# A change to a kernel

A Trainium2 kernel in raw Bass. Each change is traced through the code before it is run; then its result is given, and at the end why.

## The inputs

The reference program's inputs, by name, type and shape:

~~~text
x: float32 [16, 64, 256]
ctx_2048: float32 [16, 64, 256]
L0_xattn_wq: float32 [256, 256]
L0_xattn_bq: float32 [256]
L0_xattn_wkv: float32 [512, 256]
L0_xattn_bkv: float32 [512]
L0_xattn_wp: float32 [256, 256]
L0_xattn_bp: float32 [256]
L0_ffn_gate_weight: float32 [8, 256]
L0_ffn_gate_w: float32 [8, 176, 256]
L0_ffn_up_w: float32 [8, 176, 256]
L0_ffn_down_w: float32 [8, 256, 176]
L0_ffn_sh_gate_w: float32 [352, 256]
L0_ffn_sh_up_w: float32 [352, 256]
L0_ffn_sh_down_w: float32 [256, 352]
L1_xattn_Wq: float32 [256, 2048]
L1_xattn_Wk: float32 [256, 2048]
L1_xattn_Wv: float32 [256, 2048]
L1_xattn_Wo: float32 [2048, 256]
L1_ffn_W: float32 [256, 256]
L1_ffn_b: float32 [256]
L1_ffn_lora_A: float32 [8, 16, 256]
L1_ffn_lora_B: float32 [8, 256, 16]
L1_ffn_gate_w: float32 [8, 256]
L1_ffn_gate_b: float32 [8]
L2_xattn_Wh: float32 [2, 128, 128]
L2_xattn_wg_w: float32 [256, 256]
L2_xattn_wo_w: float32 [256, 256]
L2_xattn_gn_gamma: float32 [256]
L2_xattn_gn_beta: float32 [256]
L2_ffn_Wg: float32 [256, 8]
L2_ffn_W1: float32 [8, 256, 704]
L2_ffn_W3: float32 [8, 256, 704]
L2_ffn_W2: float32 [8, 704, 256]
L3_ffn_W_q: float32 [256, 128]
L3_ffn_keys: float32 [2, 64, 64]
L3_ffn_down_embed: float32 [512, 256]
L3_ffn_up_embed: float32 [512, 256]
L3_ffn_gate_w: float32 [256, 1024]
L3_ffn_up_w: float32 [256, 1024]
L3_ffn_down_w: float32 [1024, 256]
~~~

## The kernel

This version passes the check below. Parts that the changes do not touch are left out, as marked.

~~~python
import itertools
from contextlib import ExitStack, contextmanager
import concourse.bass as bass
import numpy as np
from concourse import mybir
F32 = mybir.dt.float32
I32 = mybir.dt.int32
U32 = mybir.dt.uint32
ALU = mybir.AluOpType
ACT = mybir.ActivationFunctionType
AX = mybir.AxisListType
P = 128
T = 1024
D = 256
KB = D // P
NT = T // P
# ... lines 17 to 54 left out
class Core:
# ... lines 56 to 69 left out
    def count_masks(self, n):
        self.masks_made += n
        return self.masks_made - n
# ... lines 73 to 79 left out
    def take(self, *dims, dt=F32, rows=P):
        n = int(np.prod(dims))
        assert self.at + n <= self.width, (self.at, n, self.width)
        ap = self.buf[0:rows, self.at:self.at + n]
        self.at += n
        if dt != F32:
            ap = ap.bitcast(dt)
        if len(dims) > 1:
            names = "abcde"[:len(dims)]
            ap = ap.rearrange(f"p ({' '.join(names)}) -> p {' '.join(names)}",
                              **{c: d for c, d in zip(names[1:], dims[1:])})
        return ap
# ... lines 92 to 94 left out
def shared(nc, ctx, dram):
    k = Core(nc, ctx, dram)
    k.X = k.sb("X", [P, NT, D])
# ... lines 98 to 107 left out
    k.ident = k.sb("ident", [P, P])
# ... lines 109 to 116 left out
    k.half = k.sb("half", [P, NT])
# ... lines 118 to 122 left out
    k.bank = k.ctx.enter_context(nc.psum_tensor("bank", [P, 8, 512], F32))
    k.big = k.sb("big", [P, 38200])
# ... lines 125 to 133 left out
    k.masks = k.sem("masks")
# ... lines 135 to 142 left out
def constants(k):
    def pool(e):
        e.memset(k.ident[:, :], 0.0).then_inc(k.const, 1)
# ... lines 146 to 154 left out
        e.memset(k.half[:, :], -0.5).then_inc(k.const, 1)
# ... lines 156 to 159 left out
        e.affine_select(out=k.ident[:, :], in_=k.ident[:, :], compare_op=ALU.not_equal, fill=1.0,
# ... lines 161 to 202 left out
def ln_rstd_pool(e, k, at, p):
    e.wait_ge(k.ln_var, at + 1)
    e.tensor_tensor(k.rstd[at % NT][:, :], k.ve[at % NT][:, :], k.half[:, 0:1], ALU.pow).then_inc(k.ln_rstd, 1)
def ln_rstd_tiles_pool(e, k, at0, t0, t1):
    e.wait_ge(k.ln_var, at0 + t1)
    e.tensor_tensor(k.rstd_all[:, t0:t1], k.ve_all[:, t0:t1], k.half[:, t0:t1], ALU.pow).then_inc(k.ln_rstd, t1 - t0)
# ... lines 209 to 237 left out
def ln_turn_pe(e, k, at, p, b):
    e.wait_ge(k.ln_out, at + 1)
    e.wait_ge(k.xt_sb, at + 1)
    for kb in range(KB):
        ins = e.transpose(k.bank[:, b, kb * P:(kb + 1) * P], k.xs[p][:, kb * P:(kb + 1) * P],
                          k.ident[:, :])
    ins.then_inc(k.xt_ps, 1)
def ln_copy_act(e, k, at, dst, b):
    e.wait_ge(k.xt_ps, at + 1 + CREDIT)
    e.copy(dst, k.bank[:, b, 0:D].rearrange("p (k m) -> p k m", k=KB)).then_inc(k.xt_sb, 1)
def qdq_dve(e, ch, src, dst, s3, scaled=True):
    am, s, rs = s3[:, 0:1], s3[:, 1:2], s3[:, 2:3]
    ch.step(e.tensor_reduce(am, src, AX.X, ALU.max, apply_absolute_value=True))
# ... lines 251 to 259 left out
        ins = e.matmul(out, a, b, start=start and n == 0, stop=stop and n == len(pairs) - 1)
    return ins
def attention_qdq(k, l):
    H, HD = 16, 16
# ... lines 264 to 266 left out
    A = Arena(k.arena_buf, 16200)
# ... lines 268 to 280 left out
    mx, ri = [A.take(H) for _ in (0, 1)], [A.take(H) for _ in (0, 1)]
# ... lines 282 to 286 left out
    S = {n: k.sem("a0_" + n) for n in per_tile + ("wq_ld", "wk_ld", "wp_ld", "w_dq", "w_ps", "w_sb", "hd", "p_sb",
                                                 "pt_ps", "pt_sb")}
# ... lines 289 to 291 left out
    masks0 = k.count_masks(12)
    TO, K, SC, V, O = 0, 1, 2, 6, 7
    def half(c):
# ... lines 295 to 307 left out
    def pool(e):
        e.memset(unround, -ROUND).then_inc(k.masks, 1)
        e.memset(head, 1.0).then_inc(k.masks, 1)
        e.wait_ge(k.masks, masks0 + 2)
        e.affine_select(out=head, in_=head, compare_op=ALU.is_ge, fill=0.0, base=0,
                        pattern=[[-HD, RG * 2]], channel_multiplier=1).then_inc(k.masks, 1)
        e.wait_ge(k.masks, masks0 + 3)
        e.affine_select(out=head, in_=head, compare_op=ALU.is_ge, fill=0.0, base=HD - 1,
                        pattern=[[HD, RG * 2]], channel_multiplier=-1).then_inc(k.masks, 1)
        ln_rstd_pool(e, k, at0, 0)
        e.memset(vbd[0], 0.0).then_inc(k.masks, 1)
        e.memset(vbd[1], 0.0).then_inc(k.masks, 1)
        ln_rstd_pool(e, k, at0 + 1, 1)
        ones = [vbd[p].rearrange("p b h c d -> p (b h) c d")[:, :, :, HD] for p in (0, 1)]
        e.wait_ge(k.masks, masks0 + 6)
        e.memset(ones[0], 1.0).then_inc(k.masks, 1)
        e.memset(ones[1], 1.0).then_inc(k.masks, 1)
        e.wait_ge(k.masks, masks0 + 8)
        for p in (0, 1):
            e.affine_select(out=ones[p], in_=ones[p], compare_op=ALU.is_ge, fill=0.0, base=0,
                            pattern=[[0, H], [-SEQ, 2]], channel_multiplier=1).then_inc(k.masks, 1)
        e.wait_ge(k.masks, masks0 + 10)
        for p in (0, 1):
            e.affine_select(out=ones[p], in_=ones[p], compare_op=ALU.is_ge, fill=0.0, base=SEQ - 1,
                            pattern=[[0, H], [SEQ, 2]], channel_multiplier=-1).then_inc(k.masks, 1)
# ... lines 333 to 363 left out
    def dve(e):
# ... lines 365 to 377 left out
        def maxima(t):
            p = t % 2
            e.wait_ge(S["s_ps"], t + 1)
            s = k.bank[:, SC:SC + RG, 0:4 * SEQ].rearrange("p r (h m) -> p r h m", m=SEQ)
            m = mx[p].rearrange("p (r h) -> p r h", r=RG)
            ch.step(e.tensor_reduce(m, s, AX.X, ALU.max))
            e.tensor_tensor(pr[p], s, bc(m, 3, SEQ), ALU.subtract).then_inc(S["d_sb"], 1)
# ... lines 385 to 397 left out
        front = k.front.get(1)
# ... lines 399 to 403 left out
        e.wait_ge(k.masks, masks0 + 4)
# ... lines 405 to 413 left out
        for i in range(NT):
            maxima(i)
# ... lines 416 to 443 left out
    def act(e):
        def weights(w, b):
            e.wait_ge(S["w_ps"], w + 1)
            turned = k.bank[:, b, :].rearrange("p (k m) -> p k m", k=KB)
            if w == 0:
                e.wait_ge(k.masks, masks0 + 1)
                e.activation(wT[w], turned, ACT.Identity, bias=unround).then_inc(S["w_sb"], 1)
            else:
                e.copy(wT[w], turned).then_inc(S["w_sb"], 1)
# ... lines 453 to 477 left out
        def turned(t):
            for n in (0, 1):
                e.wait_ge(S["pt_ps"], 2 * t + n + 1)
                e.copy(pT[t % 2][:, 4 * n:4 * n + 4], k.bank[:, SC + n, :].rearrange("p (h m) -> p h m", m=P))\
                    .then_inc(S["pt_sb"], 1)
        def values(t):
            e.wait_ge(S["v_ps"], t + 1)
            e.wait_ge(k.masks, masks0 + 12)
            if t >= 2:
                e.wait_ge(S["o_ps"], t - 1)
            for c in (0, 1):
                ins = e.copy(vbd[t % 2][half(c), :, :, c, 0:HD],
                             k.bank[half(c), V, 0:D].rearrange("p (b h d) -> p b h d", b=2, d=HD))
# ... lines 491 to 514 left out
        front = k.front.get(1)
# ... lines 516 to 521 left out
    def pe(e):
        bank = k.bank
        def weights(w, b):
            e.wait_ge(S["w_dq"], 2 * w + 2)
            for ob in range(KB):
                for kb in range(KB):
                    ins = e.transpose(bank[:, b, kb * D + ob * P:kb * D + (ob + 1) * P],
                                      wn[w][:, ob, kb * P:(kb + 1) * P], k.ident[:, :])
            ins.then_inc(S["w_ps"], 1)
        def turn(t):
# ... lines 532 to 534 left out
            for kb in range(KB):
                ins = e.transpose(bank[:, TO, kb * P:(kb + 1) * P], k.xs[t % 2][:, kb * P:(kb + 1) * P], k.ident[:, :])
# ... lines 537 to 550 left out
        def values(t):
# ... lines 552 to 555 left out
            for b in (0, 1):
                for kb in range(KB):
                    for c in (0, 1):
                        ins = e.matmul(bank[half(c), V, b * P:(b + 1) * P],
# ... lines 560 to 562 left out
        def scores(t):
# ... lines 564 to 567 left out
            for kb in range(KB):
                for b in (0, 1):
                    for r in range(RG):
                        q = slice(r * R, (r + 1) * R)
                        ins = e.matmul(bank[half(b), SC + r, kb * P:(kb + 1) * P], qT[t % 2][q, kb, half(b)],
                                       kbd[t % 2][q, kb, b].rearrange("p j m -> p (j m)"), start=True, stop=True)
            ins.then_inc(S["s_ps"], 1)
        def turned(t):
            for n in (0, 1):
                e.wait_ge(S["p_sb"], 2 * t + n + 1)
                for i in range(4):
                    ins = e.transpose(bank[:, SC + n, i * P:(i + 1) * P],
                                      pr[t % 2][:, 2 * n + i // 2, 2 * (i % 2):2 * (i % 2) + 2]
                                      .rearrange("p j m -> p (j m)"), k.ident[:, :])
                ins.then_inc(S["pt_ps"], 1)
        def outputs(t):
# ... lines 584 to 587 left out
            for i in range(HP):
                h = 4 * (i % 2) + i // 2
                for b in (0, 1):
                    ins = e.matmul(bank[half(b), O, h * 2 * (HD + 1):(h + 1) * 2 * (HD + 1)], pT[t % 2][:, i, half(b)],
                                   vbd[t % 2][:, b, h].rearrange("p c d -> p (c d)"), start=True, stop=True)
            ins.then_inc(S["o_ps"], 1)
        def out_rows(t):
            e.wait_ge(S["o_sb"], t + 1)
            e.wait_ge(S["q_sb"], min(t + 3, NT))
            for kb in range(KB):
                ins = e.transpose(bank[:, TO, kb * P:(kb + 1) * P], os[t % 2][:, kb * P:(kb + 1) * P], k.ident[:, :])
# ... lines 599 to 636 left out
        front = k.front.get(1)
# ... lines 638 to 659 left out
MOE_SEMS = ("gate_ld", "wts", "xn_st", "lg_ps", "mx", "ex", "mk", "cnt", "hot", "inv_ps", "inv_sb", "inv_t", "inv", "eid",
            "xg0", "xg1", "xg2", "xg3", "xgt_ps", "xgt_sb", "gu_ps", "hs", "h_sb", "ht_ps", "ht_act",
            "y_ps", "y_sb", "y_st0", "y_st1", "ga0", "ga1", "back0", "back1", "back2", "back3", "dv0", "dv1", "sh_ps", "sh_s", "sh_u", "sh_h", "shy_ps", "shy")
def experts(k, l, F, row, base, shared_expert, prefix):
# ... lines 664 to 679 left out
    A = Arena(k.big[:, low:3384], 3384 - low)
# ... lines 681 to 693 left out
    A = Arena(k.big[:, low:3384], 3384 - low)
# ... lines 695 to 702 left out
        A = Arena(k.big[:, 3384:16200], 16200 - 3384)
# ... lines 704 to 722 left out
        S = {n: k.sem("m_" + n) for n in MOE_SEMS}
        k.moe, k.moe_at = S, {n: 0 for n in MOE_SEMS}
    S, start = dict(k.moe), dict(k.moe_at)
# ... lines 726 to 728 left out
    ends = dict(gate_ld=16 * (1 + 4 * shared_expert), wts=16 * (1 + LAG) * E, xn_st=16 * (NT + 1 - LAG), lg_ps=NT, mx=1, ex=1, mk=1, cnt=1,
# ... lines 730 to 747 left out
    def after(e, name, n):
        e.wait_ge(S[name], start[name] + n)
    def tell(ins, name, n=1):
# ... lines 751 to 793 left out
    def pool(e):
# ... lines 795 to 825 left out
        for t in range(NT):
            if t >= 2:
                e.wait_ge(k.x_tile, done0 + t - 1)
            if t == NT - 1 and k.front.get(2):
# ... lines 830 to 833 left out
    def dve(e):
# ... lines 835 to 848 left out
        tell(e.tensor_tensor(LG, lg, bc(mxr, 2, E), ALU.subtract), "mx")
# ... lines 850 to 945 left out
        for t in range(NT):
            combine(t)
            if shared_expert and k.front.get(2):
                k.front[2]["stats"](e, t)
                for n in {5: (0, 1), 6: (2, 3), 7: (4, 5, 6, 7)}.get(t, ()):
                    k.front[2]["norm"](e, n)
    def rows_in(e, t):
# ... lines 953 to 956 left out
        e.copy(dst, k.bank[:, TURN[t % 2], 0:D].rearrange("p (k m) -> p k m", k=KB)).then_inc(k.xt_sb, 1)
    def turn_x(e, t):
        e.wait_ge(k.ln_out, at0 + t + 1)
        e.wait_ge(k.xt_sb, at0 + t + 1)
        for kb in range(KB):
            ins = e.transpose(k.bank[:, TURN[t % 2], kb * P:(kb + 1) * P], XN[:, t, kb * P:(kb + 1) * P], k.ident[:, :])
# ... lines 963 to 984 left out
    def act(e):
        for t in range(ahead, NT):
            rows_in(e, t)
        def shared(n):
# ... lines 989 to 993 left out
            tell(e.copy(sh[0:m, n // 3, n % 3], k.bank[0:m, b + 1, :]), "sh_u")
        after(e, "mx", 1)
# ... lines 996 to 999 left out
        def rows(s):
# ... lines 1001 to 1003 left out
            tell(e.copy(xgT[s % 2], k.bank[:, XT[s % 2], 0:D].rearrange("p (k m) -> p k m", k=KB)), "xgt_sb")
# ... lines 1005 to 1014 left out
        def turned(s):
# ... lines 1016 to 1018 left out
            tell(e.copy(hT[s % 2][0:row], k.bank[0:row, HT[s % 2], 0:NB * P].rearrange("p (b m) -> p b m", m=P)), "ht_act")
# ... lines 1020 to 1036 left out
    def pe(e):
        bank = k.bank
# ... lines 1039 to 1081 left out
        tell(e.transpose(bank[:, INV, P:P + TILES], invT[0:TILES], k.ident[0:TILES, 0:TILES]), "inv_t")
# ... lines 1083 to 1087 left out
        def turn(s):
# ... lines 1089 to 1091 left out
            for kb in range(KB):
                ins = e.transpose(bank[:, XT[s % 2], kb * P:(kb + 1) * P], xg[:, s % RING, kb * P:(kb + 1) * P], k.ident[:, :])
# ... lines 1094 to 1120 left out
        def turn_h(s):
# ... lines 1122 to 1124 left out
            for b in range(NB):
                ins = e.transpose(bank[0:row, HT[s % 2], b * P:(b + 1) * P], hh[:, b * row:(b + 1) * row], k.ident[:, :])
# ... lines 1127 to 1160 left out
def attention_wide(k, l):
    H, HD = 16, 128
# ... lines 1163 to 1165 left out
    A = Arena(k.arena_buf, 16200)
# ... lines 1167 to 1176 left out
    mx, sm, ri = A.take(NT), A.take(NT), A.take(NT)
    assert A.at <= 8000
    A = Arena(k.big[:, 8000:16200], 8200)
    kT = [A.take(T) for _ in range(FIRST)]
    v = A.take(FIRST, NT, HD)
    S = {n: k.sem("a2_" + n) for n in
         ("w0", "w1", "w2", "w3", "o0", "o1", "f_ps", "f_sb", "s_ps", "d_sb", "p_sb", "pb", "qk_ps", "qk_sb", "v_ps", "v_sb", "pt_ps",
          "pt_dve", "wo_ps", "wo_sb", "c_ps", "c_sb")}
# ... lines 1185 to 1188 left out
    QK0, VB, CB, SB_, TB = 0, 2, 4, 6, 7
# ... lines 1190 to 1235 left out
    def front_turn(e, t):
        e.wait_ge(k.ln_out, at0 + t + 1)
        e.wait_ge(k.xt_sb, at0 + CREDIT + max(t // 2 * 2 - 2, 0))
        for kb in range(KB):
            ins = e.transpose(k.bank[:, QK0 + t // 2 % 2, t % 2 * D + kb * P:t % 2 * D + (kb + 1) * P],
                              XS[:, t, kb * P:(kb + 1) * P], k.ident[:, :])
        ins.then_inc(k.xt_ps, 1)
    def front_rows(e, t):
        e.wait_ge(k.xt_ps, at0 + t + 2 + CREDIT)
        e.copy(k.XNT[:, :, t * P:(t + 2) * P].rearrange("p k (q m) -> p q k m", q=2),
# ... lines 1246 to 1251 left out
    def dve(e):
        ch = k.chain(e, "dve")
        e.sem_inc(S["wo_sb"], 2)
        def v_copy(h):
            if value_steps(h) is None:
                return
            pair, half, n = value_steps(h)
            s = 2 * (pair % 2)
            e.wait_ge(S["v_ps"], n + 1)
            e.tensor_copy(v[:, s:s + 2, 4 * half:4 * half + 4],
                          k.bank[:, VB:VB + 2, :].rearrange("p b (t i d) -> p i (b t) d", i=2, d=HD)).then_inc(S["v_sb"], 1)
        def softmax(h):
            e.wait_ge(S["s_ps"], h + 1)
            s = k.bank[:, SB_, :].rearrange("p (t m) -> p t m", m=SEQ)
            ch.step(e.tensor_reduce(mx, s, AX.X, ALU.max))
            e.tensor_tensor(s_sb, s, bc(mx, 2, SEQ), ALU.subtract).then_inc(S["d_sb"], 1)
# ... lines 1268 to 1297 left out
    def act_first(e):
        for n in range(2 * FIRST):
# ... lines 1300 to 1304 left out
            if n % 2 == 0:
                ins = e.copy(kT[n // 2], b.rearrange("p b n -> p (b n)"))
            else:
                ins = e.copy(v[:, :, n - 1:n + 1], b.rearrange("p b (h d) -> p h b d", d=HD))
# ... lines 1309 to 1311 left out
    def act(e):
        def qk_copy(h):
            for n in range(2 if h < FIRST else 4):
# ... lines 1315 to 1317 left out
                else:
                    ins = e.copy(kT[h % FIRST][:, (n - 2) * HALF:(n - 1) * HALF], k.bank[:, QK0 + n % 2, :])
# ... lines 1320 to 1323 left out
        def rest(h):
            e.wait_ge(S["c_ps"], h + 1)
            e.copy(cT.rearrange("p (t b m) -> p b t m", b=2, m=SEQ),
# ... lines 1327 to 1357 left out
    def pe(e):
        bank = k.bank
# ... lines 1360 to 1371 left out
        def values(pair, half, n):
            e.wait_ge(vsem[pair % 2], vsem_at[pair % 2] + 16 * (pair // 2 + 1))
            if n > 0:
                e.wait_ge(S["v_sb"], n)
            for i in range(4):
                t = 4 * half + i
                ins = mm(e, bank[:, VB + i // 2, (i % 2) * 2 * HD:(i % 2 + 1) * 2 * HD],
                         [(k.CTXT[:, kb, t * P:(t + 1) * P], wv[pair % 2][:, kb]) for kb in range(KB)])
# ... lines 1380 to 1389 left out
        def turn_p(h):
# ... lines 1391 to 1393 left out
            for i in range(NT // 2):
                ins = e.transpose(bank[:, TB, i * P:(i + 1) * P], pb[:, 2 * i:2 * i + 2].rearrange("p t m -> p (t m)"),
                                  k.ident[:, :])
# ... lines 1397 to 1445 left out
def lora_mixture(k, l):
    E, R = EXPERTS, 16
    at0, done0 = 8 * l, LOADED + 8 * l
    A = Arena(k.big[:, 0:3500], 3500)
# ... lines 1450 to 1461 left out
    S = {n: k.sem("l3_" + n) for n in ("ld", "xa_ps", "xa_sb", "shift", "exp", "xw", "at_ps", "at_sb", "y_ps", "x_pre")}
# ... lines 1463 to 1504 left out
    def act(e):
        def rows(t):
            ln_copy_act(e, k, at0 + t, k.xT[t % 2][:, :, :], TURN + t % 2)
        def first(t):
            e.wait_ge(S["xa_ps"], t + 1)
            e.copy(XA[:, t], k.bank[:, XAB + t % 2, 0:E + E * R]).then_inc(S["xa_sb"], 1)
# ... lines 1511 to 1517 left out
        for t in range(NT):
            e.wait_ge(kv["kv_ps"], t + 1)
            e.copy(kv["K"][:, t].rearrange("p h m -> p (h m)"), k.bank[:, XAB + t % 2, 0:2 * P])
            e.copy(kv["V"][:, t], k.bank[:, XAB + t % 2, 2 * P:2 * P + D]).then_inc(kv["kv_sb"], 1)
        for t in range(NT):
# ... lines 1523 to 1525 left out
            e.copy(xaT[t % 2], k.bank[:, TURN + t % 2, 0:P]).then_inc(S["at_sb"], 1)
    def pe(e):
        bank = k.bank
# ... lines 1529 to 1548 left out
        def turn_a(t):
# ... lines 1550 to 1552 left out
            e.transpose(bank[:, TURN + t % 2, 0:P], XA[:, t, E:E + E * R], k.ident[:, :]).then_inc(S["at_ps"], 1)
# ... lines 1554 to 1572 left out
def retention_buffers(k):
    W = Arena(k.late[:, 4100:6900], 2800)
    H, HD = 2, 128
# ... lines 1576 to 1581 left out
def retention(k, l):
    H, HD = 2, 128
# ... lines 1584 to 1587 left out
    A, B = Arena(k.big[:, 0:5688], 5688), Arena(k.late[:, 96:2048], 1952)
# ... lines 1589 to 1594 left out
    masks0 = k.count_masks(1)
    S = {n: k.sem("r4_" + n) for n in ("q_ps", "q_sb", "wr", "wg", "s_ps", "abd", "o_ps", "var", "root", "yn", "yt_ps",
                                       "yt_sb", "y_ps")}
    QG, SB_, TURN, O, Y = 0, 3, 4, 0, 6
    g = k.dram
    def half(c):
# ... lines 1601 to 1605 left out
    def pool(e):
# ... lines 1607 to 1610 left out
        e.memset(abd, 0.0).then_inc(k.masks, 1)
# ... lines 1612 to 1618 left out
        for t in range(NT):
            e.wait_ge(S["var"], t + 1)
            e.tensor_tensor(k.rstd[t % 2][:, :], k.ve[t % 2][:, :], k.half[:, 0:1], ALU.pow).then_inc(S["root"], 1)
    def dve(e):
# ... lines 1623 to 1630 left out
        e.wait_ge(k.masks, masks0 + 1)
# ... lines 1632 to 1663 left out
    def act(e):
        def rows(t):
            ln_copy_act(e, k, at0 + t, k.xT[t % 2][:, :, :], TURN + t % 2)
        def queries(t):
# ... lines 1668 to 1671 left out
            e.copy(qs[t % 2], k.bank[:, QG + t % 2, 0:2 * P].rearrange("p (h m) -> p h m", h=H)).then_inc(S["q_sb"], 1)
# ... lines 1673 to 1677 left out
            queries(t)
        for t in range(NT):
            e.wait_ge(S["yt_ps"], t + 1)
            if t >= 2:
                e.wait_ge(S["y_ps"], t - 1)
            e.copy(yT[t % 2], k.bank[:, TURN + t % 2, 0:D].rearrange("p (k m) -> p k m", k=KB)).then_inc(S["yt_sb"], 1)
    def pe(e):
        bank = k.bank
        def turn(t):
            ln_turn_pe(e, k, at0 + t, t % 2, TURN + t % 2)
        def queries(t):
            e.wait_ge(k.xt_sb, at0 + t + 1 + CREDIT)
            if t >= 2:
                e.wait_ge(S["wr"], t - 1)
            for h in range(H):
                e.matmul(bank[:, QG + t % 2, h * P:(h + 1) * P], wh[:, h], k.xT[t % 2][:, h], start=True, stop=True)
            mm(e, bank[:, QG + t % 2, 2 * P:2 * P + D], [(k.xT[t % 2][:, kb], wg[:, kb]) for kb in range(KB)])\
                .then_inc(S["q_ps"], 1)
        def scores(t):
            e.wait_ge(S["q_sb"], t + 1)
            for h in range(H):
                for b in (0, 1):
                    for c in (0, 1):
                        ins = e.matmul(bank[half(c), SB_, h * SEQ:(h + 1) * SEQ], K[:, t, h, half(b)], qs[t % 2][:, h, half(b)],
                                       start=False, stop=False, skip_group_check=True)
            ins.then_inc(S["s_ps"], 1)
        def outs(t):
            if t >= 3:
                e.wait_ge(S["yn"], t - 2)
            for h in range(H):
                ins = e.matmul(bank[:, O + t % 3, h * P:(h + 1) * P], abd[:, h].rearrange("p b s -> p (b s)"),
                               V[:, t, h * P:(h + 1) * P], start=True, stop=True)
            ins.then_inc(S["o_ps"], 1)
        def turn_y(t):
            e.wait_ge(S["yn"], t + 1)
            if t >= 2:
                e.wait_ge(S["yt_sb"], t - 1)
            for kb in range(KB):
                ins = e.transpose(bank[:, TURN + t % 2, kb * P:(kb + 1) * P], yn[t % 2][:, kb * P:(kb + 1) * P], k.ident[:, :])
            ins.then_inc(S["yt_ps"], 1)
        def project(t):
            e.wait_ge(S["yt_sb"], t + 1)
            if t >= 2:
                e.wait_ge(k.x_tile, done0 + t - 1)
            mm(e, bank[:, Y + t % 2, 0:D], [(yT[t % 2][:, kb], wo[:, kb]) for kb in range(KB)]).then_inc(S["y_ps"], 1)
        e.wait_ge(r4["kv_sb"], NT)
        SS = bank[:, SB_, 0:H * SEQ]
        e.matmul(SS, k.zeros[:, 0:P], k.zeros[:, 0:H * SEQ], start=True, stop=False, skip_group_check=True)
        turn(0)
        for t in range(NT):
            if t + 1 < NT:
                turn(t + 1)
            queries(t)
            if t > 0:
                scores(t - 1)
        scores(NT - 1)
        e.matmul(SS, k.zeros[:, 0:P], k.zeros[:, 0:H * SEQ], start=False, stop=True, skip_group_check=True)\
            .then_inc(S["s_ps"], 1)
        e.wait_ge(S["abd"], 1)
        e.wait_ge(S["wr"], NT)
        for t in range(3):
            outs(t)
        for t in range(NT):
            turn_y(t)
            if t + 3 < NT:
                outs(t + 3)
            project(t)
    return dict(sp=sp, pool=pool, dve=dve, act=act, pe=pe)
def decay_masks(heads, n):
    gam = np.float32(1.0) - np.float32(2.0) ** (np.float32(-5.0) - np.arange(heads, dtype=np.float32))
    idx = np.arange(n, dtype=np.float32)
    expo = idx[None, :] - idx[:, None]
    d = np.where(expo[None] <= 0, gam[:, None, None].astype(np.float64) ** expo[None], 0.0)
    d = d / np.sqrt(d.sum(axis=-1))[:, None, :]
    return d.astype(np.float32).transpose(2, 0, 1)
def feature_attention(k, l):
    G = 8
    J = 4
    R = 32
    RG = P // R
# ... lines 1758 to 1767 stand in the diff
    at0, done0 = 8 * l, LOADED + 8 * l
    masks0 = k.count_masks(10)
    A, B = Arena(k.big[:, 3384:16200], 16200 - 3384), Arena(k.late, 8800)
    cr, sel = A.take(NT, 2, D), A.take(4, P)
    tm = [A.take(J, D) for _ in (0, 1)]
    xm = [B.take(J, D) for _ in (0, 1)]
    cm = [B.take(J, D) for _ in (0, 1)]
    nm = [A.take(2, P) for _ in (0, 1)]
    nT = [A.take(D) for _ in (0, 1)]
    cv = [A.take(KB, GT, R) for _ in (0, 1)]
    pt = [B.take(RG, 2, D) for _ in (0, 1)]
    vs, od = A.take(2 * D), A.take(2 * D)
    rec, tmp = A.take(D), A.take(D)
    names = ("ld", "cm", "xm", "cv", "s_ps", "mx", "nt_ps", "nm", "t_ps", "ex", "v_ps", "vs", "o_ps", "od", "v_sb")
    S, start = k.again(names)
    for n in ("tm", "less", "sel"):
        S[n], start[n] = k.sem("f6_" + n), 0
    k.f6_out, k.f6_out_at = S["od"], start["od"] + NT
    if l >= 6:
        k.front[6] = {}
    y_ps, y_all = k.moe["y_ps"], k.moe_at["y_ps"]
    def ready(e):
        e.wait_ge(y_ps, y_all)
# ... lines 1791 to 1809 stand in the diff
        return b if u < LAST else SBK + SBN - 1
    def strips(pair):
        return (0, 1) if pair == A_ else (2, 3)
    def sp_first(e):
        e.wait_ge(k.moe["y_ps"], k.moe_at["y_ps"] - TILES + NT)
        e.dma_start(cr, k.dram["f6_keys"]).then_inc(S["ld"], 16)
        e.wait_ge(k.moe["y_ps"], k.moe_at["y_ps"] - TILES + 2 * NT)
        e.dma_start(sel, k.dram["f6_tables"]).then_inc(S["sel"], 16)
    def pool(e):
        def keys(t):
            if t >= 2:
                after(e, "s_ps", STEPS * UNITS * (t - 1))
            e.tensor_tensor(cm[t % 2].rearrange("p (v j) d -> p v j d", j=2), bc(cr[:, t], 2, 2),
                            bc(k.strip8[:, :].rearrange("p (v j) -> p v j", j=2), 3, D), ALU.mult).then_inc(S["cm"], 1)
        def queries(t):
            e.wait_ge(k.ln_out, at0 + t + 1)
            if t >= 2:
                after(e, "t_ps", 2 * UNITS * (t - 1))
            e.tensor_tensor(xm[t % 2], bc(k.xs[t % 2][:, :], 1, J), bc(k.strip8[:, :], 2, D), ALU.mult)\
                .then_inc(S["xm"], 1)
        def less(t):
            after(e, "xm", t + 1)
            for jp in (0, 1):
                after(e, "tm", 2 * t + jp + 1)
                both = xm[t % 2][:, 2 * jp:2 * jp + 2]
                e.tensor_tensor(both, both, tm[t % 2][:, 2 * jp:2 * jp + 2], ALU.add).then_inc(S["less"], 1)
        def places(p):
            return cv[p].rearrange("p k (h j) c -> p (k h) j c", j=2)
        def values(t):
            if t >= 2:
                after(e, "v_ps", UNITS * (t - 1))
            for kb in range(KB):
                src = k.CTXT[:, kb, t * P:(t + 1) * P].rearrange("p (h j c) -> p h j c", j=2, c=G)
                for j in (0, 1):
                    ins = e.tensor_copy(places(t % 2)[:, kb * G:(kb + 1) * G, j, 2 * G * j:2 * G * j + G], src[:, :, j])
            ins.then_inc(S["cv"], 1)
        for p in (0, 1):
            e.memset(nm[p], 0.0).then_inc(k.masks, 1)
        after(e, "ld", 16)
        keys(0)
        ln_rstd_pool(e, k, at0, 0)
        ln_rstd_pool(e, k, at0 + 1, 1)
        queries(0)
        keys(1)
        queries(1)
        for p in (0, 1):
            for j in (0, 1):
                e.memset(places(p)[:, :, j, 2 * G * (1 - j):2 * G * (2 - j)], 0.0).then_inc(k.masks, 1)
                e.memset(places(p)[:, :, j, 2 * G * j + G:2 * G * j + 2 * G], 1.0).then_inc(k.masks, 1)
        values(0)
        values(1)
        less(0)
        for t in range(2, NT):
            keys(t)
            ln_rstd_pool(e, k, at0 + t, t % 2)
            less(t - 1)
            queries(t)
            values(t)
        less(NT - 1)
    def dve(e):
        ch = k.chain(e, "dve")
        front = k.front.get(7)
        def norm(t):
            if t >= 2:
                after(e, "s_ps", STEPS * UNITS * (t - 1))
                after(e, "xm", t - 1)
            ln_norm_dve(e, k, at0 + t, t, t % 2).then_inc(k.ln_out, 1)
        def top(u, r):
# ... lines 1878 to 1884 stand in the diff
                            k.bank[:, step_bank(step), :].rearrange("p (j n) -> p j n", j=2), AX.X, ALU.max,
                            negate=True).then_inc(S["mx"], 1)
        def inverse(t, half):
            after(e, "od", t + 1)
            c = slice(half * P, (half + 1) * P)
            ch.step(e.reciprocal(rec[:, c], od[:, D + half * P:D + (half + 1) * P]))
        def quotient(t):
            e.tensor_tensor(tmp, od[:, 0:D], rec, ALU.mult).then_inc(S["v_sb"], 1)
        def final(t):
            after(e, "v_sb", t + 1)
# ... lines 1895 to 1902 stand in the diff
                norm(t + 2)
            if n == 2 and t > 0:
                inverse(t - 1, half)
            if n == 3 and t > 0:
                quotient(t - 1) if half == 0 else final(t - 1)
            if front:
                for f, tiles in front["dve_behind"].get((u - LAST, half), ()):
                    for t in tiles:
                        front[f](e, t)
        def x_of(t):
            if 6 in k.front:
                k.front[6]["combine"](t)
                e.wait_ge(k.x_tile, done0 - NT + t + 1)
        e.wait_ge(k.masks, masks0 + 2)
        x_of(0)
        ln_stats_dve(e, k, ch, 0, 0)
# ... lines 1919 to 1931 stand in the diff
                for n, r in ahead[half * len(ahead) // 2:(half + 1) * len(ahead) // 2]:
                    top(n, r)
                rest(u, half)
        inverse(NT - 1, 0)
        inverse(NT - 1, 1)
        quotient(NT - 1)
        final(NT - 1)
        if front:
            front["stats"](e, NT - 1)
# ... lines 1941 to 1953 stand in the diff
                ins = e.activation(tm[t % 2][:, j], nT[t % 2], ACT.Identity,
                                   scale=k.strip8[:, (j + 2) % J:(j + 2) % J + 1])
            ins.then_inc(S["tm"], 1)
        def exps(u, pairs):
            for n, pair in pairs:
                after(e, "t_ps", 2 * u + n + 1)
                if u >= 2 and n == 0:
                    after(e, "v_ps", u - 1)
                r, b = slice(strips(pair)[0], strips(pair)[1] + 1), pair_banks(u, pair)
                e.activation(pt[u % 2][:, r].rearrange("p r j n -> p r (j n)"), k.bank[:, b:b + 2, :], ACT.Exp,
                             scale=float(G) ** -0.5).then_inc(S["ex"], 1)
        def sums(t):
            after(e, "v_ps", UNITS * (t + 1))
            if t > 0:
                after(e, "o_ps", t)
            e.copy(vs, k.bank[:, VB, :]).then_inc(S["vs"], 1)
        def sorted_out(t):
            after(e, "o_ps", t + 1)
# ... lines 1972 to 1987 stand in the diff
                placed(t + 1, 1)
            if u % UNITS == 0 and t > 0:
                sums(t - 1)
            if u % UNITS == 1 and t > 0:
                sorted_out(t - 1)
        front = k.front.get(7)
        if front:
            front["rows"](e, 0)
            front["rows"](e, 2)
        sums(NT - 1)
        if front:
            front["rows"](e, 4)
        sorted_out(NT - 1)
    def pe(e):
        bank = k.bank
        def scores(u, r):
            t, b, jp = halves(u)
            step = STEPS * u + r
            if u % UNITS == 0 and r == 0:
                e.wait_ge(k.ln_out, at0 + t + 1)
                after(e, "cm", t + 1)
            if last_in_bank(step) >= 0:
                after(e, "mx", last_in_bank(step) + 1)
            q = slice(r * R, (r + 1) * R)
            e.matmul(bank[:, step_bank(step), :], k.xs[t % 2][q, b * P:(b + 1) * P],
                     cm[t % 2][q, 2 * jp:2 * jp + 2].rearrange("p j n -> p (j n)"), start=True, stop=True)\
                .then_inc(S["s_ps"], 1)
        def turned(u, pair):
# ... lines 2016 to 2026 stand in the diff
                    after(e, "ex", 2 * u - (pair == B_))
            else:
                after(e, "ex", 2 * u - 2 + (pair == A_))
                if u == LAST and pair == B_:
                    after(e, "mx", STEPS * NU)
                if u == LAST and t > 0:
                    after(e, "od", t)
            for r in strips(pair):
                q = slice(r * R, (r + 1) * R)
# ... lines 2036 to 2047 stand in the diff
            if j == 0:
                after(e, "ex", 2 * u + 2)
                if u % UNITS == 0:
                    after(e, "cv", t + 1)
                    if t > 0:
                        after(e, "vs", t)
            for r in range(RG):
                ins = e.matmul(bank[r * R:(r + 1) * R, VB, jp * D:(jp + 1) * D], cv[t % 2][:, nb, r * J + 2 * jp + j],
                               pt[u % 2][:, r, j], start=nb == 0 and jp == 0 and j == 0,
                               stop=nb == 1 and j == 1, skip_group_check=True)
            if j == 1:
                ins.then_inc(S["v_ps"], 1)
        def sort(t):
            if t == 0:
                after(e, "sel", 16)
            after(e, "vs", t + 1)
            if UNITS * (t + 1) + 1 < LAST:
                after(e, "ex", 2 * UNITS * (t + 1) + 3)
# ... lines 2066 to 2072 stand in the diff
                                   vs[:, jp * D:(jp + 1) * D], start=jp == 0, stop=jp == 1, skip_group_check=True)
# ... lines 2074 to 2084 stand in the diff
            for n, r in ahead[0:2 * (u > 0)]:
                scores(n, r)
            turned(u, B_)
# ... lines 2088 to 2093 stand in the diff
                turn_maxima(t + 1)
            if u >= LAST:
                values(u - 1, 0)
            if u % UNITS == 1 and t > 0:
                sort(t - 1)
            if u > 0:
                values(u - 1, 1)
        front = k.front.get(7)
        if front:
            for t in range(4):
                front["turn"](e, t)
        values(NU - 1, 0)
        values(NU - 1, 1)
        if front:
            for t in (4, 5):
                front["turn"](e, t)
        sort(NT - 1)
    return dict(sp_first=sp_first, pool=pool, dve=dve, act=act, pe=pe, ready=ready)
def peer_mlp(k, l):
    I = 1024
    K, TOP, NE = PEER_KEYS, PEER_TOP, PEER_EXPERTS
    RD, HALF = 64, T // 2
    IB, EB, UB = I // P, NE // P, 4
    MINE, SETS = 4, (0, 2, 6)
    at0, done0 = 8 * l, LOADED + 8 * l
    A, A2 = Arena(k.arena_buf, 16200), Arena(k.late, 8800)
    W = Arena(k.early, 13200)
    wq = W.take(KB, P)
    keys = W.take(2, K)
    wgu = W.take(KB, 4, 512)
    de, ue, dn = W.take(KB, NE), W.take(EB, D), W.take(IB, D)
    XP = k.CTXT.ap().rearrange("p k t -> p (k t)").rearrange("p (u d) -> p u d", d=D)
    qT = A.take(T)
    rs = A.take(2, NT // 2, 2 * K)
    hT = A.take(2, IB, HALF)
    eT = A.take(2, EB, HALF)
    sg = [A.take(HALF) for _ in SETS]
    away = [W.take(NE) for _ in (0, 1)]
    iota, eight = W.take(NE), W.take(TOP)
    m0, m1, m8, ex = [W.take(NT, TOP) for _ in range(4)]
    i0, i1, pk = [W.take(NT, TOP, dt=U32) for _ in range(3)]
    f0, f1, fk, fa, fb = [W.take(NT, TOP) for _ in range(5)]
    w8, ix, nix = [W.take(NT, TOP) for _ in range(3)]
    sm, ri = W.take(NT), W.take(NT)
    alls = W.take(UB, TOP, TOP)
    pick = W.take(UB, TOP, TOP)
    OB = [A2.take(TOP, NE) for _ in (0, 1)]
    names = ("ld", "xd", "xp", "q_ps", "q_sb", "k_ps", "r_sb", "g_ps", "silu", "h", "e_ps", "e_sb", "top", "exp",
             "ix", "near", "oh", "sum", "w", "wt_ps", "he", "o_ps", "st")
    S = {n: k.sem("p7_" + n) for n in names}
    g = k.dram
    masks0 = k.count_masks(2)
    TURN, QB, WT, OUT = 4, 6, 4, 6
    XS = k.big[:, 0:2048].rearrange("p (t d) -> p t d", d=D)
    DONE6 = LOADED + 8 * l
    def front_stats(e, t):
        e.wait_ge(k.x_tile, DONE6 - NT + t + 1)
        ln_stats_dve(e, k, k.chain(e, "dve"), t, t % 2)
    def front_norm(e, t):
        e.wait_ge(k.ln_rstd, at0 + t + 1)
        e.tensor_scalar(XS[:, t], k.X[:, t, :], k.mv[t][:, 0:1], k.rstd[t][:, 0:1], ALU.subtract, ALU.mult)\
            .then_inc(k.ln_out, 1)
    def front_turn(e, t):
        e.wait_ge(k.ln_out, at0 + t + 1)
        e.wait_ge(k.xt_sb, at0 + CREDIT + (7 if t == 7 else max(t // 2 * 2 - 2, 0)))
        for kb in range(KB):
            ins = e.transpose(k.bank[:, TURN + t // 2 % 2, t % 2 * D + kb * P:t % 2 * D + (kb + 1) * P],
                              XS[:, t, kb * P:(kb + 1) * P], k.ident[:, :])
        ins.then_inc(k.xt_ps, 1)
    def front_rows(e, t, n=2):
        e.wait_ge(k.xt_ps, at0 + t + n + CREDIT)
        dst = k.XNT[:, :, t // 2 * 2 * P:(t // 2 + 1) * 2 * P].rearrange("p k (h q x) -> p k h q x", h=2, q=2)
        for q in range(t % 2, t % 2 + n):
            src = k.bank[:, TURN + t // 2 % 2, q * D:(q + 1) * D].rearrange("p (k x h) -> p k h x", k=KB, h=2)
            e.copy(dst[:, :, :, q], src).then_inc(k.xt_sb, 1)
    if l >= 6:
        k.front[7] = dict(stats=front_stats, norm=front_norm, turn=front_turn, rows=front_rows,
                          dve_behind={(2, 0): (("stats", (0, 1)),), (2, 1): (("stats", (2, 3)),),
                                      (3, 0): (("stats", (4, 5)), ("norm", (0, 1))), (3, 1): (("norm", (2, 3)),),
                                      (5, 1): (("norm", (4, 5)), ("stats", (6,)), ("norm", (6,)))})
# ... lines 2174 to 2197 left out
    def pool(e):
        for t in (1,):
            if t == 1:
                e.iota(iota, pattern=[[1, NE]], base=0, channel_multiplier=0, allow_small_or_imprecise_dtypes=True)\
                    .then_inc(k.masks, 1)
                e.iota(eight, pattern=[[1, TOP]], base=0, channel_multiplier=0, allow_small_or_imprecise_dtypes=True)\
                    .then_inc(k.masks, 1)
# ... lines 2205 to 2210 left out
    def dve(e):
        ch = k.chain(e, "dve")
        def product(n):
            half, ib = n // IB, n % IB
            e.wait_ge(S["silu"], n + 1)
            e.tensor_tensor(hT[:, half, ib], sg[n % 3], k.bank[:, unit_banks(n) + 1, :], ALU.mult).then_inc(S["h"], 1)
# ... lines 2217 to 2279 left out
        e.wait_ge(k.masks, masks0 + 2)
# ... lines 2281 to 2328 left out
    def act(e):
# ... lines 2330 to 2341 left out
        def hot(n, pair):
            for m in range(n, n + pair):
# ... lines 2344 to 2351 left out
            for m in range(n, n + pair):
# ... lines 2353 to 2358 left out
        for n in (0, 1):
            e.wait_ge(S["q_ps"], n + 1)
            e.copy(qT[:, HALF * n:HALF * n + HALF].rearrange("p (j x h) -> p j h x", j=2, h=2),
                   k.bank[:, QB + n, :].rearrange("p (j h x) -> p j h x", j=2, h=2)).then_inc(S["q_sb"], 1)
        for h in (0, 1):
            e.wait_ge(S["k_ps"], h + 1)
            e.copy(rs[:, h], k.bank[:, QB + h, :].rearrange("p (u c) -> p u c", c=2 * K)).then_inc(S["r_sb"], 1)
# ... lines 2366 to 2393 left out
    def gate_up(e, n, part=(0, 1)):
        half, ib = n // IB, n % IB
        if 0 in part:
# ... lines 2397 to 2404 left out
        for b in part:
            ins = mm(e, k.bank[:, unit_banks(n) + b, :],
                     [(wgu[:, kb, 2 * (ib // 4) + b, ib % 4 * P:(ib % 4 + 1) * P],
                       k.XNT[:, kb, HALF * half:HALF * half + HALF]) for kb in range(KB)])
        if 1 in part:
# ... lines 2410 to 2426 left out
    def pe(e):
        bank = k.bank
        def embed(n):
            half, eb = n // EB, n % EB
# ... lines 2431 to 2436 left out
            mm(e, bank[:, embed_bank(n), :], [(de[:, kb, eb * P:(eb + 1) * P], k.XNT[:, kb, HALF * half:HALF * half + HALF])
                                          for kb in range(KB)]).then_inc(S["e_ps"], 1)
        def turn_w(u):
# ... lines 2440 to 2442 left out
            for b in range(EB):
                ins = e.transpose(bank[:, WT + u % 2, b * P:(b + 1) * P], OB[u % 2][:, 4, b * P:(b + 1) * P], k.ident[:, :])
# ... lines 2445 to 2496 left out
def later_layers(a, rows, cols):
# ... lines 2498 to 2529 left out
    for part, jp, r, j, c in itertools.product(range(2), range(2), range(4), range(2), range(8)):
        sel[part, jp, r, j, part, c, r, jp, j, c] = 1.0
# ... lines 2532 to 2537 left out
def program(nc, dram, out, which=range(LAYERS)):
# ... lines 2539 to 2610 left out
~~~

## The check

Each version is built for the chip and then run in the instruction-level simulator with its race detector on. The run must end, and the outputs must be finite and agree with the reference within bounds. A version can fail by a data race, a semaphore race, a deadlock, NaN or inf, wrong values, a read of memory that it has not written, or a refusal by the build. The simulator fills memory that was never written with NaN and refuses most reads of bytes that still belong to an earlier tile.

## Change 1, to the kernel above

~~~diff
--- before.py
+++ after.py
@@ -1758,10 +1758,10 @@
     GT = P // G
     UNITS = 4
     NU = UNITS * NT
-    AHEAD, FRONT = UNITS + 2, UNITS + 1
+    AHEAD = UNITS + 2
     LAST = NU - AHEAD
     STEPS = 4
-    WIDE = STEPS * UNITS
+    WIDE = STEPS * 2
     TB, SBK, SBN, VB = 0, 4, 3, 7
     NTB, OB = TB + 2, TB + 3
     A_, B_ = 0, 1
@@ -1791,19 +1791,21 @@
     def after(e, name, n):
         e.wait_ge(S[name], start[name] + n)
     def halves(u):
-        return u // UNITS, u % UNITS // 2, u % 2
+        return u // UNITS, u % 2, u % UNITS // 2
     def step_bank(step):
         return (4, 5, 6, 0, 1, 2, 3)[step % (SBN + RG)] if step < WIDE else SBK + (step - WIDE) % SBN
     def last_in_bank(step):
         return max((s for s in range(step) if step_bank(s) == step_bank(step)), default=-1)
     def units_ahead(u):
-        return [n for n in ((FRONT, AHEAD) if u == 0 else (u + AHEAD,)) if n < NU]
+        return [n for n in {0: (4,), 1: (5, 6), 2: (7, 8)}.get(u, (u + AHEAD,)) if n < NU]
     def pair_banks(u, pair):
         if u < LAST:
             return TB + strips(pair)[0]
         return (4, 2, 0)[(2 * (u - LAST) + (pair == A_)) % 3]
-    def maxima_bank(t):
-        return spare_bank(UNITS * t - 2, NTB)
+    def maxima_bank(t, part=1):
+        return VB if t == 0 and part == 1 else spare_bank(UNITS * t - 2, NTB)
+    def turns_made(t):
+        return t + 2
     def result_bank(t):
         return spare_bank(UNITS * (t + 1) + 1, OB)
     def spare_bank(u, b):
@@ -1878,7 +1880,7 @@
             t, b, jp = halves(u)
             step = STEPS * u + r
             if t >= 2 and u % UNITS == 0 and r == 0:
-                after(e, "nt_ps", t - 1)
+                after(e, "nt_ps", turns_made(t - 2))
             after(e, "s_ps", step + 1)
             c = r * R + 2 * G * (1 - jp)
             e.tensor_reduce(nm[t % 2][:, b, c:c + 2 * G:G],
@@ -1895,8 +1897,8 @@
             e.tensor_tensor(k.X[:, t, :], k.X[:, t, :], tmp, ALU.add).then_inc(k.x_tile, 1)
         def rest(u, half):
             t, n = divmod(u, UNITS)
-            if half == 1 and u < UNITS:
-                x_of(u + 4)
+            if half == 1 and u <= UNITS:
+                x_of(u + 3)
             if n == 0 and half == 0 and t + 2 < NT:
                 ln_stats_dve(e, k, ch, t + 2, t % 2)
             if n == 1 and half == 0 and t + 2 < NT:
@@ -1919,13 +1921,12 @@
         x_of(1)
         norm(0)
         ln_stats_dve(e, k, ch, 1, 1)
-        for u in range(FRONT):
+        for u in range(UNITS):
             for r in range(RG):
                 top(u, r)
-            if u == 0:
+            if u == 1:
                 norm(1)
         x_of(2)
-        x_of(3)
         for u in range(NU):
             ahead = [(n, r) for n in units_ahead(u) for r in range(RG)]
             for half in (0, 1):
@@ -1941,13 +1942,13 @@
             front["norm"](e, NT - 1)
     def act(e):
         e.sem_inc(k.xt_sb, NT)
-        def maxima(t):
-            after(e, "nt_ps", t + 1)
+        def maxima(t, part=1):
+            after(e, "nt_ps", turns_made(t) if part else 1)
             if t > 0:
                 after(e, "tm", 2 * t)
-            e.copy(nT[t % 2], k.bank[:, maxima_bank(t), 0:D]).then_inc(S["nm"], 1)
+            e.copy(nT[t % 2], k.bank[:, maxima_bank(t, part), 0:D]).then_inc(S["nm"], 1)
         def placed(t, jp):
-            after(e, "nm", t + 1)
+            after(e, "nm", turns_made(t) if t > 0 or jp else 1)
             if t >= 2:
                 after(e, "less", 2 * (t - 2) + jp + 1)
             for j in (2 * jp, 2 * jp + 1):
@@ -1972,16 +1973,19 @@
             if t > 0:
                 after(e, "v_sb", t)
             e.copy(od, k.bank[:, result_bank(t), :]).then_inc(S["od"], 1)
-        maxima(0)
+        maxima(0, 0)
         placed(0, 0)
-        placed(0, 1)
         for u in range(NU):
             t = u // UNITS
             more = t + 1 < NT
             exps(u, ((0, B_),))
+            if u == 0:
+                maxima(0)
             if u % UNITS == 2 and more:
                 maxima(t + 1)
             exps(u, ((1, A_),))
+            if u == 0:
+                placed(0, 1)
             if u % UNITS == 2 and more:
                 placed(t + 1, 0)
             if u % UNITS == 3 and more:
@@ -2016,11 +2020,11 @@
             t, nb, jp = halves(u)
             if u % UNITS == 0 and pair == B_:
                 after(e, "less", 2 * t + 1)
-            if u % UNITS == 1 and pair == B_:
+            if u % UNITS == 2 and pair == B_:
                 after(e, "less", 2 * t + 2)
             if u < LAST:
                 if u % UNITS == 3 and pair == B_ and t + 1 < NT:
-                    after(e, "nm", t + 2)
+                    after(e, "nm", turns_made(t + 1))
                 if u % UNITS == 2 and t > 0 and pair == B_:
                     after(e, "od", t)
                 if u > 0:
@@ -2036,12 +2040,12 @@
                 ins = e.matmul(bank[:, pair_banks(u, pair) + r % 2, :], cr[q, t, jp, nb * P:(nb + 1) * P],
                                xm[t % 2][q, 2 * jp:2 * jp + 2].rearrange("p j n -> p (j n)"), start=True, stop=True)
             ins.then_inc(S["t_ps"], 1)
-        def turn_maxima(t):
-            after(e, "mx", STEPS * UNITS * (t + 1))
+        def turn_maxima(t, part=1):
+            after(e, "mx", STEPS * (UNITS * t + (UNITS if part else 2)))
             if 0 < t < NT - 1:
                 after(e, "ex", 2 * UNITS * t - 3)
             for b in (0, 1):
-                ins = e.transpose(bank[:, maxima_bank(t), b * P:(b + 1) * P], nm[t % 2][:, b, :], k.ident[:, :])
+                ins = e.transpose(bank[:, maxima_bank(t, part), b * P:(b + 1) * P], nm[t % 2][:, b, :], k.ident[:, :])
             ins.then_inc(S["nt_ps"], 1)
         def values(u, j):
             t, nb, jp = halves(u)
@@ -2066,7 +2070,7 @@
             elif t == NT - 1:
                 after(e, "od", t)
             else:
-                after(e, "nm", NT)
+                after(e, "nm", turns_made(NT - 1))
             for part in (0, 1):
                 for jp in (0, 1):
                     ins = e.matmul(bank[:, result_bank(t), part * D:(part + 1) * D], sel[:, 2 * part + jp],
@@ -2074,11 +2078,11 @@
             ins.then_inc(S["o_ps"], 1)
         e.sem_inc(k.xt_ps, NT)
         after(e, "ld", 16)
-        for u in range(FRONT):
+        for u in range(UNITS):
             for r in range(RG):
                 scores(u, r)
-            if u == UNITS - 1:
-                turn_maxima(0)
+            if u == 2:
+                turn_maxima(0, 0)
         for u in range(NU):
             t = u // UNITS
             ahead = [(n, r) for n in units_ahead(u) for r in range(RG)]
@@ -2088,6 +2092,8 @@
             if 0 < u < LAST:
                 values(u - 1, 0)
             turned(u, A_)
+            if u == 0:
+                turn_maxima(0)
             for n, r in ahead[2 * (u > 0):]:
                 scores(n, r)
             if u % UNITS == 2 and t + 1 < NT:
~~~

### Trace

**Step 1. The hunks in order.**
- Constants: `FRONT` goes; `WIDE` drops from 16 to 8 steps (score banks).
- `halves`: b = u % 2 and jp = u % 4 // 2, so units 0 and 1 carry jp 0.
- `units_ahead`: u=0 gives 4, u=1 gives 5 and 6, u=2 gives 7 and 8, then u+6.
- `maxima_bank(t, part)`: bank 7 for tile 0 part 1. New `turns_made(t) = t + 2`.
- `top`: the wait on `nt_ps` becomes `turns_made(t - 2)`.
- `rest`: `x_of(u + 3)` for u <= 4.
- DVE prologue: four units, `norm(1)` after unit 1, no `x_of(3)`.
- ACT: `maxima(0, 0)` and `placed(0, 0)` early; `maxima(0)` and `placed(0, 1)` inside u=0.
- `turned`: the second `less` wait moves to unit 2 of a tile; the `nm` count is shifted.
- `turn_maxima(t, part)`: part 0 waits for `mx` 8; it reads `nm`, writes bank 2 and increments `nt_ps`.
- `sort`: `nm` count shifted.
- PE prologue: `turn_maxima(0, 0)` after unit 2's scores; `turn_maxima(0)` after `turned(0, A_)`.

**Step 2. Score banks.** Steps 0 to 7 take banks 4,5,6,0,1,2,3,4. Steps 8, 9, 10, 11 take 4,5,6,4. `last_in_bank` gives 7 for step 8, 1 for step 9, 2 for step 10 and 8 for step 11. PE therefore waits `mx` 8, 2, 3 and 9 before unit 2's four matmuls. A middle step, 40, has (40-8)%3 = 2, bank 6, previous use 37, so `mx` 38. Last step 127 has 119%3 = 2, bank 6, previous 124. Reuse is guarded by the reader's count.

**Step 3. Does the first turn find its data?** Units 0 and 1 are (b=0, jp=0) and (b=1, jp=0), steps 0 to 7. `top` writes `nm[0][:, b, c:c + 2 * G:G]` with c = 32r + 16, so columns 16 and 24 of each strip. `turn_maxima(0, 0)` waits `mx` 4*2 = 8, which covers both. The other columns were zeroed by Pool, and DVE waits `k.masks` `masks0 + 2` before any top, so PE's wait on DVE's `mx` also covers the memsets. No unwritten bytes are read.

**Step 4. Does anything write `nm[0]` while that turn reads it?** The PE order is scores(2,0..3), then `turn_maxima(0, 0)`, then scores(3,0..3). The transpose reads `nm[t % 2][:, b, :]`, all 128 columns of each b, not only the jp 0 columns.

DVE's order is tops of units 0 and 1, `norm(1)`, then tops of unit 2. Unit 2 is (t=0, b=0, jp=1), so c = 32r. The writes are columns 0 and 8 for r=0, 32 and 40 for r=1, 64 and 72 for r=2, 96 and 104 for r=3, all in `nm[0][:, 0, :]`. These lie inside the transpose's range.

**Step 5. Waits from the writer's side.** `top(2, r)` has `if t >= 2 and u % UNITS == 0 and r == 0`, which is false here. It then waits only for `s_ps` 9, 10, 11 and 12. Those are increments of scores(2,0..3), all issued before the transpose. No wait on `nt_ps` stands there. `norm(1)` takes no `nt_ps` wait either: the condition `t >= 2` is false, and the rstd wait concerns another buffer.

**Step 6. Waits from the reader's side.** The turn itself needs `mx` 8. Step 11's score needs `mx` 9, so `top(2,0)` is complete before PE reaches the turn: r=0 is ordered. For r=1, 2 and 3, which post `mx` 10, 11 and 12, no PE wait exists before the transpose. Once `s_ps` reaches 12, DVE can be writing columns 64, 72, 96 and 104 while PE streams `nm[0][:, 0, :]`. Unit 3's tops wait `s_ps` 13 and above, from matmuls behind the transposes; matmuls complete in program order per the Trainium skill's TensorE page, so those are ordered. Three tops of unit 2 remain unordered with the first transpose.

**Step 7. Do the values matter?** `placed(0, 0)` scales by `strip8` columns 2 and 3, which appear to select the jp 0 rows, so the disturbed rows may be multiplied by zero. The numbers may well come out right. The bytes are still read by one engine and written by another with no edge, and the skill's overview calls unsynchronised concurrent access to the same memory a real hazard.

**Step 8. Bank 2 for the early turn.** `maxima_bank(0, 0)` gives NTB = 2. Step 5 used bank 2, and `mx` 8 covers its read. `turned(0, B_)` writes banks 2 and 3 after `less` 1, which follows `tm` 1, which follows ACT's `nm` 1 copy. Bank 7 for part 1 is free before `values(0, 0)`, which needs `ex` 2; that increment comes from ACT's `exps(0, A_)` behind `maxima(0)`, so this is closed too.

**Step 9. Counts and a possible cycle.** `nt_ps` is 1 and 2 for tile 0, then t+2; tile 7 gives 9. `top(8, 0)` waits 2, posted at PE u=0. ACT at u=0 waits `t_ps` 1, then `nt_ps` 2; PE posts the latter after `turned(0, A_)` and `mx` 16, which DVE reaches in its prologue, behind PE's prologue scores. `placed(0, 1)` follows, then `less` 2, needed first by `turned(2, B_)`. Pool's `keys(2)` needs `s_ps` 16, available. `norm(2)` falls in rest(1), ahead of unit 8's tops. No cycle.

**Step 10. Moved `x_of`.** `x_of(3)` runs at u=0, before stats(3) at u=4; `x_of(7)` at u=4, before stats(7) at u=20. Order holds. ACT's rewrite of `nT[0]` in `maxima(0)` is ordered after its readers: `placed(0, 0)` posts `tm` 1, Pool's `less` 1 follows it, `turned(0, B_)` waits for that and posts `t_ps` 1, and the exponential between them waits for `t_ps` 1.

**Step 11. Weighing.** Deadlock, unwritten reads and wrong values found no support. The finding is the early transpose of `nm[0]`, reading all columns with only `mx` 9 guaranteed, while `top(2, 1)` to `top(2, 3)` write into them. The missing edge is there on every schedule, so the race detector is expected to report a data race on `nm` between PE and DVE.

Verdict before the run: it fails with a data race (chance of passing: 6 in 100).

### Result

The version failed with a data race.

~~~text
RaceCondition: Single-core race (core 0)
READ(big) without proper synchronization with prior op WRITE(big) which is DVE instruction #859, but this READ is only synchronized with DVE instructions through #858.
Prior Instruction I-3258 : DVE TensorReduce wait:S[a0_o_sb]>=18 out=[dt.float32@big_set+10072:[[38200, 128], [8, 2]]] in=[dt.float32@bank_set+2560:[[4096, 128], [256, 2], [1, 256]]] op=AluOpType.max axis=AxisListType.X negate=True  update:S[a0_o_ps]++1
Current Instruction I-11813 :  PE Matmult wait:S[a0_o_ps]>=16 out=[dt.float32@bank_set+1024:[[4096, 128], [1, 128]]] in=[dt.float32@ident_set:[[128, 128], [1, 128]], dt.float32@big_set+10040:[[38200, 128], [1, 128]]] start_tensor_calc=True stop_tensor_calc=True is_transpose=True tile_size=(128, 128) tile_position=(0, 0) 
~~~

## Trying a fix

Steps 5 and 6 found it. The write at `big` 10072 starts 32 columns past the read at 10040: `top(2, 1)`, DVE #859. The transpose's wait for 16 is `mx` 8; `mx` 9 covers only #858. `top(2, 1)` must wait for `nt_ps` 1.

~~~diff
--- before.py
+++ after.py
@@ -1882,4 +1882,6 @@
             if t >= 2 and u % UNITS == 0 and r == 0:
                 after(e, "nt_ps", turns_made(t - 2))
+            if u == 2 and r == 1:
+                after(e, "nt_ps", 1)
             after(e, "s_ps", step + 1)
             c = r * R + 2 * G * (1 - jp)
~~~

The wait puts `top(2, 1)` to `top(2, 3)` behind both transposes, while `mx` 9 already puts `top(2, 0)` before them. A wait at r 0 would deadlock, since step 11's score needs that top; at r 1 the turn needs nothing later than `mx` 9. The second `nt_ps` increment follows `mx` 16, so the count is safe. The residual risk is a hidden fault in the reordered units or the moved `x_of` calls. Chance of passing: 86 in 100.

The patched version passed the check.

The run confirms that the one wait closes the pair and that the reordered units and moved `x_of` calls pass this check; the patched version was not run on a chip. The patch cures the fault and keeps the early turn. It gives up the overlap of that turn with `top(2, 1)` to `top(2, 3)`. It relies on the turn standing before unit 3's scores: `scores(3, 0)` waits for `mx` 10, the count of `top(2, 1)`, so a turn moved behind it would deadlock with the new wait. Moved before unit 2's scores, the turn would need no wait on `nt_ps` for unit 2's tops, since `s_ps` 9 would then come from a matmul behind the transposes.

## Why change 1 failed

The deciding rule is the race detector's: a read needs synchronisation with each prior write to the same bytes, whether or not their values are wanted.

Before the change tile 0 had one turn, behind `mx` 16, so its tops were all complete when PE read `nm[0]`. The next tops to write that buffer, those of tile 2, waited for `nt_ps`. The early turn left that `t >= 2` guard unable to protect tile 0.

By the code a chip has the same unordered pair. Whether its results suffer is unsettled: `placed(0, 0)` scales by `strip8`, whose definition is left out, and may zero those rows.

The trace in hindsight. The forecast was right. Step 6 decided it: `mx` 9 orders only `top(2, 0)` among unit 2's tops, and r=1, 2 and 3 stay free. Steps 3 to 5 supply the columns and the absent wait, and recount correctly. Step 7 rests on a guess about `strip8` ("appear to select"), which the result does not settle. The failing run confirms bank 2 for the early turn. The deadlock doubt of step 9 was not settled by that stop, but the patched version keeps that order of waits, adds one on `nt_ps`, and ended its run.

To carry over. When a change adds an earlier read of a buffer still being filled, compare the full range read with every later write to it, and count which of those writes the reader's waits cover, even if only part of the data is wanted. Each of the others must be ordered after the read.
